# A change to a kernel

A Trainium2 kernel in raw Bass. Each change is traced through the code before it is run; then its result is given, and at the end why.

## The inputs

From the reference program:

~~~python
kernel_name = 'mk_gps_d1_gnn_r8_a1f707'
~~~

The reference program's inputs, by name, type and shape:

~~~text
x: float32 [1250, 512]
src: int32 [40000]
dst: int32 [40000]
edge_attr_20: float32 [40000, 20]
edge_attr_3: float32 [40000, 3]
edge_weight: float32 [40000]
L0_gnn_W_in2f_s: float32 [128, 128]
L0_gnn_W_in2f_v: float32 [128, 128]
L0_gnn_Wf1: float32 [20, 128]
L0_gnn_bf1: float32 [128]
L0_gnn_Wf2: float32 [128, 768]
L0_gnn_bf2: float32 [768]
L0_gnn_W1_s: float32 [256, 128]
L0_gnn_W1_v: float32 [256, 128]
L0_gnn_W2_s: float32 [128, 128]
L0_gnn_W2_v: float32 [128, 128]
L0_mix_Wq: float32 [512, 512]
L0_mix_bq: float32 [512]
L0_mix_Wk: float32 [512, 512]
L0_mix_bk: float32 [512]
L0_mix_Wv: float32 [512, 512]
L0_mix_bv: float32 [512]
L0_mix_Wo: float32 [512, 512]
L0_mix_bo: float32 [512]
L0_mix_gamma: float32 [512]
L0_mix_beta: float32 [512]
L0_ffn_router_w: float32 [8, 512]
L0_ffn_w_gate: float32 [8, 512, 1024]
L0_ffn_w_up: float32 [8, 512, 1024]
L0_ffn_w_down: float32 [8, 1024, 512]
~~~

## The kernel

This version passes the check below. Parts that the changes do not touch are left out, as marked.

~~~python
from contextlib import ExitStack
import concourse.bass as bass
from concourse import mybir
import numpy as np
F32 = mybir.dt.float32
BF16 = mybir.dt.bfloat16
I32 = mybir.dt.int32
U32 = mybir.dt.uint32
ALU = mybir.AluOpType
ACT = mybir.ActivationFunctionType
AX = mybir.AxisListType
P = 128
N, D = 1250, 512
# ... lines 14 to 27 stand in the diff
NB = NG * TS
assert N <= W * NB
# ... lines 30 to 35 left out
SMAX = (MAXIT + 1) * NS // TS
SCOLS = -(-SMAX // P)
ZB = 3
# ... lines 39 to 44 stand in the diff
GT = P // GR
ZG = -(-(NB + 1) * GT // P)
ZR = NB * GR // P
ZI = ZG + ZR
H = 8
EX, HID = 8, 1024
HM = HID // P
BLK = 128
NBLK = 2 * N // BLK + EX
# ... lines 54 to 56 left out
Y1 = float(np.sqrt(3.0 / (4.0 * np.pi)))
# ... lines 58 to 60 left out
C_ID, C_TRI, C_IOTA = 0, P, 2 * P
# ... lines 62 to 76 stand in the diff
    c[:, C_TRI:C_TRI + P] = np.triu(np.ones((P, P)), 1)
# ... lines 78 to 87 stand in the diff
    pick = c[:, C_PICK:C_REACH].reshape(P, ZI, NB)
    for d in range(ZI):
        b = d * (P // GT) + p // GT if d < ZG else (d - ZG) * (P // GR) + p // GR
        pick[p[b < NB], d, b[b < NB]] = 1.0
        c[:, C_REACH + d] = p % GT * GR if d < ZG else GR - 1 - p % GR
        spare = NT * GT + d * P + p if d < ZG else (NT + ZG * GR + d - ZG) * P + p
        own = p % GT if d < ZG else p % GR
        if d < ZG:
            spare = np.where(b == NB, own, spare)
        c[:, C_SPARE + d], c[:, C_OWN + d] = spare, own - spare
    for b in range(NB):
        c[b, C_SEL + b] = c[P // 2 + b, C_SEL + b] = 1.0
    c[:, C_COL + NB - 1] = c[:, C_COL + NB - 1 + P // 2] = 1.0
    return c
class Chain:
    def __init__(self, eng, sem):
        self.eng, self.sem, self.n = eng, sem, 0
    def __call__(self, ins):
        self.n += 1
        ins.then_inc(self.sem, 1)
        self.eng.wait_ge(self.sem, self.n)
def gps_layer(nc, t, out):
    ctx = ExitStack()
    with ctx:
        def sb(name, shape, dt=F32):
            return ctx.enter_context(nc.sbuf_tensor(name, shape, dt))
        def sem(name):
            return ctx.enter_context(nc.semaphore(name))
        table = nc.dram_tensor("node_table", (N, D), F32, kind="Internal").ap()
        edge_list = nc.dram_tensor("edge_list", ((NT + ZG * GR + ZR) * P, RECW), F32, kind="Internal").ap()
        z_rows = nc.dram_tensor("z_rows", (N, D), F32, kind="Internal").ap()
        slot_token = nc.dram_tensor("slot_token", ((NBLK + 1) * BLK, 1), I32, kind="Internal").ap()
# ... lines 120 to 126 stand in the diff
        mv = sb("mv", [P, NC_, 2])
        rstd = sb("rstd", [P, NC_])
        small = sb("small", [P, 4])
        st_group = sb("st_group", [1, SCOLS * P], I32)
        scratch = sb("scratch", [P, TS * SCOLS * P])
        st_tile = scratch[0:1, :].bitcast(I32).rearrange("p (j s) -> p j s", j=TS)
# ... lines 133 to 147 left out
        load_c = sem("load_c")
# ... lines 149 to 173 stand in the diff
            picked = sbi("picked", [P, ZI, NB])
            tail, tail_r, tail_ok = sbi("tail", [P, ZI]), sbi("tail_r", [P, ZI]), sbi("tail_ok", [P, ZI])
            tail_i, rest_i, zero_at = sbi("tail_i", [P, ZI], I32), sbi("rest_i", [P, ZI], I32), sbi("zero_at", [P, ZI], I32)
# ... lines 177 to 179 left out
            tile0, tile1 = sbi("tile0", [P, NG, TS]), sbi("tile1", [P, NG, TS])
            spread = sbi("spread", [P, TS, NG])
# ... lines 182 to 190 stand in the diff
            eq = sbi("eq", [P, 2, QC, W])
# ... lines 192 to 194 left out
            bf2, brow = ks[:3, 0, :], ks[:3, 1, :]
            xT = sbi("xT", [P, DJ, N])
            xn = sbi("xn", [P, NC_, D])
            wq, wk, wv, wo = (sbi(n, [P, DJ, D]) for n in ("wq", "wk", "wv", "wo"))
            rows = sbi("rows", [P, 5, D])
            bq = sbi("bq", [P, DJ])
            vs = sbi("vs", [P, 2, DJ, P + 2])
            den = sbi("den", [P, 2, H])
# ... lines 203 to 211 stand in the diff
            member_s, cast_s, col_mm, counted, tile_mm, based, diag_s, row_mm = (sem(n_) for n_ in (
# ... lines 213 to 226 stand in the diff
            load_m, zeros_out = sem("load_m"), sem("zero_rows_out")
            k_mm, v_mm, k_biased, v_rows, k_exp, ks_rows, kv_mm, kvb_s = (sem(n_) for n_ in (
# ... lines 229 to 232 left out
            nchain, mchain, achain = sem("norm_chain"), sem("mix_chain"), sem("mix_chain_a")
# ... lines 234 to 240 stand in the diff
            NORM_AT = {8: (0, 1), 9: (2, 3), 10: (4, 5), 11: (6, 7), 12: (8, 9)}
# ... lines 242 to 252 left out
            assert PROJ_END <= NQ
# ... lines 254 to 271 stand in the diff
                        sp.dma_start(bf2[k:k + 1, :], t["bf2"]).then_inc(load_e, 16)
                    sp.dma_start(w_in[:, 0, :], t["L0_gnn_W_in2f_s"]).then_inc(load_w, 16)
                    sp.dma_start(w_in[:, 1, :], t["L0_gnn_W_in2f_v"]).then_inc(load_w, 16)
# ... lines 275 to 277 left out
                    sp.dma_start(w2[:, 0, :], t["L0_gnn_W2_s"]).then_inc(load_w, 16)
                    sp.dma_start(w2[:, 1, :], t["L0_gnn_W2_v"]).then_inc(load_w, 16)
                    sp.dma_start(routw[:], t["routw"]).then_inc(load_w, 16)
                    sp.dma_start(wk[:], t["wk"]).then_inc(load_m, 16)
                    sp.dma_start(wv[:], t["wv"]).then_inc(load_m, 16)
                    for i, n in enumerate(("bk", "bv", "bo", "gamma", "beta")):
                        sp.dma_start(rows[:, i, :], t[n].to_broadcast([P, D])).then_inc(load_m, 16)
# ... lines 285 to 287 left out
                    sp.wait_ge(zeros_made, 1)
# ... lines 289 to 326 stand in the diff
                    pool.wait_ge(zeros_made, 1)
# ... lines 328 to 331 left out
                    for u in range(NQ):
                        if u == 0:
                            pool.wait_ge(placed_cols, 1)
# ... lines 335 to 341 stand in the diff
                                out=edge_list, out_offset=bass.IndirectOffsetOnAxis(ap=place[:n_, c:c + 1].bitcast(U32), axis=0),
# ... lines 343 to 364 stand in the diff
                        if c == 0:
                            pe.wait_ge(pos_read, 2 * NB)
                            pe.wait_ge(tabs_done, 1)
                        if c >= 2:
                            pe.wait_ge(turned_copied, c - 1)
                        for j in range(DJ):
                            src = xn[:CR, c, 0:P] if j == 0 else xn[:CR, c, P + j - 1:D:3]
                            ins = nc.tensor.transpose(bank[c % 2][:, j * CR:(j + 1) * CR], src, const[:CR, C_ID:C_ID + CR])
                        ins.then_inc(pe_s, 1)
                    def table_rows(c):
# ... lines 375 to 384 stand in the diff
                        if c == 0:
# ... lines 386 to 388 left out
                        for j in range(DJ):
                            ins = nc.tensor.matmul(bank[c % 2][:CR, :], xT[:, j, c * CR:(c + 1) * CR], wk[:, j, :],
# ... lines 391 to 402 stand in the diff
                        pe.wait_ge(v_rows, c + 1)
# ... lines 404 to 445 left out
                        ins.then_inc(p_mm, 1)
# ... lines 447 to 460 stand in the diff
                        position(b, b, 0, CC)
# ... lines 462 to 475 stand in the diff
                        if u - 1 in TURN_AT:
# ... lines 477 to 491 left out
                        if u - 1 in PROJ_AT:
# ... lines 493 to 508 stand in the diff
                            act.wait_ge(zeroed, 16 * ZI)
# ... lines 510 to 512 left out
                    def copy_table(c):
# ... lines 514 to 520 stand in the diff
                            act.wait_ge(table_out[c], 16 * (NC_ // 2))
                        else:
                            act.wait_ge(ks_rows, c - 1)
                        nc.scalar.activation(ke[:CR, c % 2, :], kt_[:CR, c % 2, :], ACT.Relu, scale=-1.0).then_inc(achain, 1)
                        act.wait_ge(achain, c + 1)
                        nc.scalar.activation(ke[:CR, c % 2, :], ke[:CR, c % 2, :], ACT.Exp, scale=-1.0).then_inc(k_exp, 1)
# ... lines 527 to 537 left out
                    def copy_o(c):
# ... lines 539 to 543 left out
                        nc.scalar.copy(aoT[:, c % 2, :, :], bank[2][:, 0:DJ * CR].rearrange("p (j n) -> p j n", j=DJ)).then_inc(o_turned, 1)
                    def root(c):
                        r = rstd[:CR, c:c + 1]
                        act.wait_ge(mvar, c + 1)
                        nc.scalar.activation(r, r, ACT.Ln).then_inc(mlog, 1)
                        act.wait_ge(mlog, c + 1)
# ... lines 550 to 569 stand in the diff
                            act.wait_ge(root_ln, 1)
                            nc.scalar.activation(rstd[:CR, :], rstd[:CR, :], ACT.Exp, scale=-0.5).then_inc(root_done, 1)
# ... lines 572 to 584 left out
                def _(dve):
# ... lines 586 to 610 stand in the diff
                                                       ALU.subtract, ALU.max).then_inc(x_read, 1)
                    def position(n_, b, c0, c1):
                        dve.wait_ge(pos_mm, n_ + 1)
# ... lines 614 to 620 stand in the diff
# ... lines 621 to 645 left out
                        nc.vector.tensor_tensor(tb[:, 0:TS, :].rearrange("p j s -> p s j"), t_lo[:], t_hi[:], ALU.mult).then_inc(tabs_s, 1)
                    def keys(c):
# ... lines 648 to 650 left out
                        nc.vector.tensor_tensor(kt_[:CR, c % 2, :], bank[c % 2][:CR, :], rows[:CR, 0, :], ALU.add).then_inc(k_biased, 1)
                    def values(c):
# ... lines 653 to 659 stand in the diff
# ... lines 660 to 706 left out
                    def mixed(c):
                        yy = y[:CR, c % 2, :]
                        dve.wait_ge(mroot, c + 1)
                        mlink(nc.vector.tensor_scalar(yy, yy, mv[:CR, c, 0:1], rstd[:CR, c:c + 1], ALU.subtract, ALU.mult))
# ... lines 711 to 736 stand in the diff
# ... lines 737 to 739 left out
# ... lines 740 to 771 stand in the diff
# ... lines 772 to 799 left out
# ... lines 800 to 807 stand in the diff
# ... lines 808 to 1229 left out
        with ExitStack() as inner:
            def sbi(name, shape, dt=F32):
                return inner.enter_context(nc.sbuf_tensor(name, shape, dt))
# ... lines 1233 to 1241 left out
            with nc.Block() as block:
# ... lines 1243 to 1246 left out
                def _(sp):
                    with sp.Fori(0, EX // 2 - 1) as e2:
                        for u in range(2):
                            end = sp.value_load(starts[0:1, bass.ds(e2 * 2 + (u + 1), 1)], min_val=1, max_val=NBLK)
# ... lines 1251 to 1264 left out
                def _(pe):
# ... lines 1266 to 1273 left out
                    with pe.Fori(0, EX // 2) as e2:
                        for u in range(2):
                            first = pe.value_load(starts[0:1, bass.ds(e2 * 2 + u, 1)], min_val=0, max_val=NBLK)
                            end = pe.value_load(starts[0:1, bass.ds(e2 * 2 + (u + 1), 1)], min_val=1, max_val=NBLK)
# ... lines 1278 to 1360 left out
def kernel(**inputs):
    import concourse.bacc as bacc
# ... lines 1363 to 1386 stand in the diff
        "wq": _by_component(a["L0_mix_Wq"]), "wk": _by_component(a["L0_mix_Wk"]), "wv": _by_component(a["L0_mix_Wv"]),
        "wo": np.ascontiguousarray(a["L0_mix_Wo"].reshape(DJ, P, D).transpose(1, 0, 2)),
        "bq": np.ascontiguousarray(a["L0_mix_bq"].reshape(DJ, P).T),
# ... lines 1390 to 1396 stand in the diff
# ... lines 1397 to 1405 left out
~~~

## The check

Each version is built for the chip and then run in the instruction-level simulator with its race detector on. The run must end, and the outputs must be finite and agree with the reference within bounds. A version can fail by a data race, a semaphore race, a deadlock, NaN or inf, wrong values, a read of memory that it has not written, or a refusal by the build. The simulator fills memory that was never written with NaN and refuses most reads of bytes that still belong to an earlier tile.

## Change 1, to the kernel above

~~~diff
--- before.py
+++ after.py
@@ -14,14 +14,17 @@
 NC_, CR = 10, 125
 DJ = D // P
 E = 40000
-EC = 313
+EP, EC = 125, 320
+assert EP * EC == E
 EF = E // P
 ELAST = E - EF * P
-assert EC == EF + 1 and 0 < ELAST < P
-EM = 320
+EK = EF + 1
+assert 0 < ELAST < P and EK <= EC
 QC = 4
-NQ = -(-EC // QC)
+NQ = -(-EK // QC)
 FG = 4
+GC = FG * QC
+NF = -(-NQ // FG)
 W = 32
 NG = -(-N // P)
 TS = P // W
@@ -39,6 +42,8 @@
 YB = 10
 SC = 16
 R = 20
+REC = 32
+RC, RONE, RY = 20, 21, 24
 RO, RDST, RECW = P, 2 * P, 2 * P + 4
 NT = E // P + 1 + NB + 1
 GR = 16
@@ -62,15 +67,15 @@
 C_REV = C_IOTA + NB
 C_ONE = C_REV + EX
 C_TILE = C_ONE + P
-NCONST = C_TILE + SCOLS
-C_TRI2 = 0
+NKEEP = C_TILE + SCOLS
+C_TRI2 = NKEEP
 C_PICK = C_TRI2 + P
 C_REACH = C_PICK + ZI * NB
 C_SPARE = C_REACH + ZI
 C_OWN = C_SPARE + ZI
 C_SEL = C_OWN + ZI
 C_COL = C_SEL + NB
-NSORT = C_COL + P + NB - 1
+NCONST = C_COL + P + NB - 1
 def constants():
     c = np.zeros((P, NCONST), np.float32)
     c[:, C_ID:C_ID + P] = np.eye(P)
@@ -78,10 +83,7 @@
     c[:, C_IOTA:C_IOTA + NB] = np.arange(NB)
     c[:, C_REV:C_REV + EX] = EX - np.arange(EX)
     c[:, C_ONE:C_ONE + P] = 1.0
-    c[:, C_TILE:] = np.arange(P)[:, None] + P * np.arange(SCOLS)
-    return c
-def sort_constants():
-    c = np.zeros((P, NSORT), np.float32)
+    c[:, C_TILE:NKEEP] = np.arange(P)[:, None] + P * np.arange(SCOLS)
     half = np.triu(np.ones((P // 2, P // 2)), 1)
     c[:P // 2, C_TRI2:C_TRI2 + P // 2] = c[P // 2:, C_TRI2 + P // 2:C_TRI2 + P] = half
     p = np.arange(P)
@@ -120,7 +122,7 @@
         y_rows = nc.dram_tensor("y_rows", (NBLK * BLK, D), F32, kind="Internal").ap()
         psum = ctx.enter_context(nc.psum_tensor("psum", [P, 8 * 512], F32))
         bank = [psum[:, i * 512:(i + 1) * 512] for i in range(8)]
-        const = sb("const", [P, NCONST])
+        const = sb("const", [P, NKEEP])
         ident = const[:, C_ID:C_ID + P]
         xrow = sb("xrow", [P, NC_, D])
         stats = sb("stats", [P, NC_, 6])
@@ -149,25 +151,24 @@
         load_x = sem("load_x")
         load_e = sem("load_e")
         load_s = sem("load_s")
-        load_r = sem("load_r")
         load_f = sem("load_f")
         load_w = sem("load_w")
         with ExitStack() as inner:
             def sbi(name, shape, dt=F32):
                 return inner.enter_context(nc.sbuf_tensor(name, shape, dt))
-            to_i = sbi("to_i", [P, EC], I32)
-            sconst = sbi("sconst", [P, NSORT])
-            at_i = sbi("at_i", [P, EC], I32)
-            at_f = sbi("at_f", [P, EC])
-            bk = sbi("bk", [P, EC], BF16)
-            from_i = sbi("from_i", [P, EC], I32)
-            member_ = sbi("member", [P, NB * EM], BF16)
-            member = member_[:].rearrange("p (b t) -> p b t", b=NB)[:, :, 0:EC]
+            to_i = sbi("to_i", [P, EK], I32)
+            sconst = sbi("sconst", [P, NCONST - NKEEP])
+            at_i = sbi("at_i", [P, EK], I32)
+            at_f = sbi("at_f", [P, EK])
+            bk = sbi("bk", [P, EK], BF16)
+            from_i = sbi("from_i", [P, EK], I32)
+            member_ = sbi("member", [P, NB * EC], BF16)
+            member = member_[:].rearrange("p (b t) -> p b t", b=NB)[:, :, 0:EK]
             cum = to_i[:].bitcast(F32)
             base_i = at_i
-            base = sbi("base", [P, EC], BF16)
-            place_f = sbi("place_f", [P, 2, EC])
-            place = sbi("place", [P, EC], I32)
+            base = sbi("base", [P, EK], BF16)
+            place_f = sbi("place_f", [P, 2, EK])
+            place = sbi("place", [P, EK], I32)
             tri_b, sel_b, col_b = sbi("tri_b", [P, P], BF16), sbi("sel_b", [P, NB], BF16), sbi("col_b", [P, P + NB - 1], BF16)
             cnt_i, nt, off, end = sbi("edges_i", [P, 1], I32), sbi("nt", [P, 1]), sbi("off", [P, 1]), sbi("end", [P, 1])
             diag = sbi("diag", [P // 2, 3, NB])
@@ -182,9 +183,9 @@
             tb = sbi("tb", [P, TS + 1, SCOLS])
             t_lo, t_hi = sbi("t_lo", [P, SCOLS, TS]), sbi("t_hi", [P, SCOLS, TS])
             half = sbi("half", [P, 1])
-            geo = sbi("geo", [P, 6, EC])
-            vec, wgt, rn, rsq = geo[:, 0:3, :], geo[:, 3, :], geo[:, 4, :], geo[:, 5, :]
-            cc = sbi("cc", [P, EC, TS])
+            raw = sbi("raw", [P, 2, GC, REC])
+            rsq, rn, rc = sbi("rsq", [P, GC, 3]), sbi("rn", [P, 2, GC]), sbi("rc", [P, GC])
+            cc = sbi("cc", [P, 2, GC, TS])
             wf1 = sbi("wf1", [P, QC * P])
             fT = sbi("fT", [P, 2, FG, P])
             soft = sbi("soft", [P, 2, QC * P])
@@ -203,9 +204,8 @@
             spare = member_[:].bitcast(F32)
             qT = spare[:, 0:DJ * N].rearrange("p (m n) -> p m n", m=DJ)
             ke = spare[:, DJ * N:DJ * N + 2 * D].rearrange("p (a d) -> p a d", a=2)
-            geo_ = geo[:].rearrange("p a t -> p (a t)")
-            kt_ = geo_[:, 0:2 * D].rearrange("p (a d) -> p a d", a=2)
-            kvb = geo_[:, 2 * D:2 * D + DJ * (P + 2)].rearrange("p (g d) -> p g d", g=DJ)
+            kt_ = sbi("kt_", [P, 2, D])
+            kvb = sbi("kvb", [P, DJ, P + 2])
             zeros = xT[:].rearrange("p m n -> p (m n)")[:, 0:GR * RECW]
             qe, tab, y, ao = ke, ke, ks, kt_
             aoT = vs[:].rearrange("p a g d -> p (a g d)")[:, 0:2 * DJ * CR].rearrange("p (a j n) -> p a j n", a=2, j=DJ)
@@ -213,14 +213,15 @@
                 "member_done", "constants_cast", "counts_mm", "tiles_counted", "tile_starts_mm", "bases_done", "diagonals", "rows_mm"))
             pos_mm, pos_read, placed_cols, zero_idx, zeros_made, zeroed = (sem(n_) for n_ in (
                 "positions_mm", "positions_read", "places_done", "zero_rows_found", "tail_zeros", "tail_zeros_out"))
-            chain_p, sq_done, len_ln, len_root, inv_len, cc_done, half_done = (sem(n_) for n_ in (
-                "unit_vectors", "squares_done", "length_log", "length_root", "inverse_length", "factors_done", "half_done"))
+            raw_in = [sem("edges_in0"), sem("edges_in1")]
+            cleared, wf1_clear, one_done, raw_turned, f_done, sq_done, len_ln, inv_len, cc_done= (sem(n_) for n_ in (
+                "inputs_cleared", "radial_weights_cleared", "ones_column", "edges_turned", "edges_copied",
+                "squares_done", "length_log", "inverse_length", "factors_done"))
             tabs_s, tabs_mm, tabs_done, bias_z = sem("tables_found"), sem("tables_mm"), sem("tables_done"), sem("bias_cleared")
-            q_in = [sem("radial_in0"), sem("radial_in1")]
             quad_mm, quad_exp, capped, quad_ln, x_read, hot_done = (sem(n_) for n_ in (
                 "radial_mm", "radial_exp", "radial_capped", "radial_ln", "records_made", "onehots_done"))
             placed = [sem(f"records_placed{i}") for i in range(3)]
-            chain = sem("sort_chain")
+            chain, gchain = sem("sort_chain"), sem("weights_chain")
             var_ready, root_ln, root_done, mean_s, pe_s = (sem(n_) for n_ in ("var_ready", "norm_log", "norm_root", "norm_done", "turned"))
             turned_copied, table_mm, table_copied, table_out = (
                 sem("turned_copied"), sem("table_mm"), sem("table_copied"), [sem("table_out0"), sem("table_out1")])
@@ -234,7 +235,9 @@
             QS = [(m, n0, nn) for m in range(DJ) for n0, nn in COLS]
             HP = bank[6:8]
             CC, MM = 64, 5
-            RING = 5
+            PB, TQ = (bank[0], bank[1], bank[2], bank[4]), bank[3]
+            TAB = (bank[0], bank[1], bank[2], bank[4], bank[5])
+            RING = len(PB)
             POS_AT = {u: range((u - 1) * 4, u * 4) for u in range(1, 11)}
             STAT_AT = {2: (0, 1), 3: (2, 3), 4: (4, 5), 5: (6, 7), 6: (8, 9)}
             ROOT_AT = 7
@@ -254,18 +257,29 @@
             with nc.Block() as block:
                 @block.sync
                 def _(sp):
-                    sp.dma_start(to_i[:], t["src"]).then_inc(load_s, 16)
-                    sp.dma_start(sconst[:], t["sort_consts"]).then_inc(load_c, 16)
-                    sp.dma_start(const[:], t["consts"]).then_inc(load_c, 16)
-                    sp.dma_start(vec[:], t["vector"]).then_inc(load_r, 16)
-                    sp.dma_start(wgt[:], t["weight"]).then_inc(load_r, 16)
-                    sp.dma_start(wf1[:], t["wf1"]).then_inc(load_f, 16)
-                    def radial(g):
-                        n_ = min(FG, NQ - g * FG)
-                        sp.dma_start(fT[:, g % 2, 0:n_, :], t["radial"][:, g * FG:g * FG + n_, :]).then_inc(q_in[g % 2], 16)
-                    radial(0)
-                    sp.dma_start(from_i[:], t["dst"]).then_inc(load_e, 16)
-                    radial(1)
+                    flat = lambda n: t[n].rearrange("p t -> (p t)")
+                    main = lambda n: flat(n)[0:P * EF].rearrange("(p t) -> p t", t=EF)
+                    last = lambda n: flat(n)[P * EF:E].rearrange("(p t) -> p t", t=1)
+                    rows_ = t["records"].rearrange("p t r -> (p t) r")
+                    sp.dma_start(to_i[:, 0:EF], main("src")).then_inc(load_s, 16)
+                    sp.wait_ge(cleared, 1)
+                    sp.dma_start(to_i[:ELAST, EF:EK], last("src")).then_inc(load_s, 16)
+                    sp.dma_start(sconst[:], t["consts"][:, NKEEP:]).then_inc(load_c, 16)
+                    sp.dma_start(const[:], t["consts"][:, 0:NKEEP]).then_inc(load_c, 16)
+                    def edges(g):
+                        c0, n_ = g * GC, min(GC, EF - g * GC)
+                        sp.dma_start(raw[:, g % 2, 0:n_, :], rows_[0:P * EF, :].rearrange("(p t) r -> p t r", t=EF)[:, c0:c0 + n_, :]).then_inc(raw_in[g % 2], 16)
+                        if c0 + n_ == EF:
+                            sp.dma_start(raw[:ELAST, g % 2, n_, :], rows_[P * EF:E, :]).then_inc(raw_in[g % 2], 16)
+                    sp.wait_ge(cleared, 2)
+                    edges(0)
+                    edges(1)
+                    sp.wait_ge(wf1_clear, 1)
+                    for j in range(QC):
+                        sp.dma_start(wf1[j * W:j * W + R, j * P:(j + 1) * P], t["L0_gnn_Wf1"]).then_inc(load_f, 16)
+                        sp.dma_start(wf1[j * W + RONE:j * W + RONE + 1, j * P:(j + 1) * P], t["bf1"].rearrange("p o -> o p")).then_inc(load_f, 16)
+                    sp.dma_start(from_i[:, 0:EF], main("dst")).then_inc(load_e, 16)
+                    sp.dma_start(from_i[:ELAST, EF:EK], last("dst")).then_inc(load_e, 16)
                     for c in range(NC_):
                         sp.dma_start(xrow[:CR, c, :], t["x"][c * CR:(c + 1) * CR, :]).then_inc(load_x, 16)
                     for k in range(3):
@@ -289,38 +303,25 @@
                     for b in range(MINBLK, NBLK):
                         sp.dma_start(y_rows[b * BLK:(b + 1) * BLK, :], zeros[:, 0:D]).then_inc(zeros_out, 16)
                     for u in range(NQ):
-                        if u % FG == 0 and FG < u + FG < NQ:
-                            g = u // FG + 1
-                            sp.wait_ge(quad_mm, (g - 1) * FG)
-                            radial(g)
+                        if u % FG == 3 and u // FG + 2 < NF:
+                            g = u // FG + 2
+                            sp.wait_ge(raw_turned, g - 1)
+                            sp.wait_ge(cc_done, g - 1)
+                            edges(g)
                         if u - 2 in TURN_AT:
                             c = TURN_AT[u - 2]
                             sp.wait_ge(table_copied, c + 1)
                             sp.dma_start(table[c * CR:(c + 1) * CR, :], tab[:CR, c % 2, :]).then_inc(table_out[c % 2], 16)
-                    sp.wait_ge(load_e, 16 * 4)
+                    sp.wait_ge(load_e, 16 * 5)
                     sp.wait_ge(load_w, 16 * 8)
                     sp.wait_ge(load_m, 16 * 10)
                     for i in range(2):
                         sp.wait_ge(table_out[i], 16 * (NC_ // 2))
                 @block.gpsimd
                 def _(pool):
-                    link = Chain(pool, chain_p)
-                    nc.gpsimd.memset(half[:], 0.5).then_inc(half_done, 1)
+                    nc.gpsimd.memset(half[:], 0.5)
+                    nc.gpsimd.memset(wf1[:], 0.0).then_inc(wf1_clear, 1)
                     nc.gpsimd.memset(zeros, 0.0).then_inc(zeros_made, 1)
-                    pool.wait_ge(load_r, 16 * 2)
-                    link(nc.gpsimd.tensor_tensor(rn[:], vec[:, 0, :], vec[:, 0, :], ALU.mult))
-                    for i in (1, 2):
-                        link(nc.gpsimd.tensor_tensor(rsq[:], vec[:, i, :], vec[:, i, :], ALU.mult))
-                        ins = nc.gpsimd.tensor_tensor(rn[:], rn[:], rsq[:], ALU.add)
-                        if i == 1:
-                            link(ins)
-                    ins.then_inc(sq_done, 1)
-                    nc.gpsimd.tensor_copy(cc[:, :, 0], wgt[:])
-                    pool.wait_ge(inv_len, 1)
-                    link(nc.gpsimd.tensor_tensor(rn[:], rn[:], wgt[:], ALU.mult))
-                    for i in range(3):
-                        ins = nc.gpsimd.tensor_tensor(cc[:, :, 1 + i], vec[:, i, :], rn[:], ALU.mult)
-                    ins.then_inc(cc_done, 1)
                     nc.gpsimd.memset(ones3[:], 1.0)
                     nc.gpsimd.memset(bias3[:], 0.0).then_inc(bias_z, 1)
                     pool.wait_ge(zero_idx, 1)
@@ -335,7 +336,7 @@
                         if u == CC // QC:
                             pool.wait_ge(placed_cols, 2)
                         pool.wait_ge(x_read, u + 1)
-                        for j in range(min(QC, EC - u * QC)):
+                        for j in range(min(QC, EK - u * QC)):
                             c = u * QC + j
                             n_ = P if c < EF else ELAST
                             nc.gpsimd.indirect_dma_start(
@@ -343,22 +344,31 @@
                                 in_=rec[:n_, u % 3, j, :], in_offset=None).then_inc(placed[u % 3], 16)
                     pool.wait_ge(zeroed, 16 * ZI)
                     for i in range(3):
-                        pool.wait_ge(placed[i], 16 * sum(min(QC, EC - u * QC) for u in range(i, NQ, 3)))
+                        pool.wait_ge(placed[i], 16 * sum(min(QC, EK - u * QC) for u in range(i, NQ, 3)))
                 @block.tensor
                 def _(pe):
                     def quad(u):
                         g = u // FG
-                        pe.wait_ge(q_in[g % 2], 16 * (g // 2 + 1))
+                        pe.wait_ge(f_done, g + 1)
+                        k_ = W * min(QC, EK - u * QC)
                         if u == 0:
-                            pe.wait_ge(load_f, 16)
+                            pe.wait_ge(load_f, 16 * 2 * QC)
                         if u >= 2:
                             pe.wait_ge(x_read, u - 1)
-                        nc.tensor.matmul(HP[u % 2][:], fT[:, g % 2, u % FG, :], wf1[:], start=True, stop=True).then_inc(quad_mm, 1)
+                        nc.tensor.matmul(HP[u % 2][:, 0:k_ * P // W], fT[:k_, g % 2, u % FG, :], wf1[:k_, 0:k_ * P // W], start=True, stop=True).then_inc(quad_mm, 1)
+                    def turn_edges(g):
+                        pe.wait_ge(one_done, g + 1)
+                        if g >= 1:
+                            pe.wait_ge(f_done, g)
+                        for i in range(min(FG, NQ - g * FG)):
+                            n_ = min(QC, EK - (g * FG + i) * QC)
+                            ins = nc.tensor.transpose(TQ[:W * n_, i * P:(i + 1) * P], raw[:, g % 2, i * QC:i * QC + n_, :].rearrange("p t r -> p (t r)"), ident)
+                        ins.then_inc(raw_turned, 1)
                     def position(n_, b, c0, c1):
                         if n_ >= RING:
                             pe.wait_ge(pos_read, n_ - RING + 1)
-                        nc.tensor.matmul(bank[n_ % RING][:, 0:c1 - c0], tri_b[:], member[:, b, c0:c1], start=True, stop=False)
-                        nc.tensor.matmul(bank[n_ % RING][:, 0:c1 - c0], sel_b[:, b:b + 1].to_broadcast([P, P]), base[:, c0:c1],
+                        nc.tensor.matmul(PB[n_ % RING][:, 0:c1 - c0], tri_b[:], member[:, b, c0:c1], start=True, stop=False)
+                        nc.tensor.matmul(PB[n_ % RING][:, 0:c1 - c0], sel_b[:, b:b + 1].to_broadcast([P, P]), base[:, c0:c1],
                                          start=False, stop=True).then_inc(pos_mm, 1)
                     def turn_x(c):
                         pe.wait_ge(mean_s, c + 1)
@@ -375,10 +385,10 @@
                         pe.wait_ge(turned_copied, c + 1)
                         if c == 0:
                             pe.wait_ge(load_w, 16 * 8)
-                        if c >= 2:
-                            pe.wait_ge(table_copied, c - 1)
+                        if c >= 1:
+                            pe.wait_ge(table_copied, c)
                         for j in range(DJ):
-                            ins = nc.tensor.matmul(bank[2 + c % 2][:CR, j * P:(j + 1) * P], xT[:, j, c * CR:(c + 1) * CR],
+                            ins = nc.tensor.matmul(bank[2][:CR, j * P:(j + 1) * P], xT[:, j, c * CR:(c + 1) * CR],
                                                    w_in[:, min(j, 1), :], start=True, stop=True)
                         ins.then_inc(table_mm, 1)
                     def keys(c):
@@ -391,12 +401,12 @@
                                                    start=(j == 0), stop=(j == DJ - 1))
                         ins.then_inc(k_mm, 1)
                     def values(c):
-                        if c < 2:
+                        if c == 0:
                             pe.wait_ge(table_copied, NC_)
                         else:
-                            pe.wait_ge(v_rows, c - 1)
+                            pe.wait_ge(v_rows, c)
                         for j in range(DJ):
-                            ins = nc.tensor.matmul(bank[2 + c % 2][:CR, :], xT[:, j, c * CR:(c + 1) * CR], wv[:, j, :],
+                            ins = nc.tensor.matmul(bank[2][:CR, :], xT[:, j, c * CR:(c + 1) * CR], wv[:, j, :],
                                                    start=(j == 0), stop=(j == DJ - 1))
                         ins.then_inc(v_mm, 1)
                     def kv_sums(c):
@@ -447,14 +457,15 @@
                     pe.wait_ge(cast_s, 1)
                     for b in range(NB):
                         pe.wait_ge(member_s, b + 1)
-                        ins = nc.tensor.matmul(bank[MM][:, 0:EC], col_b[:, NB - 1 - b:NB - 1 - b + P], member[:, b, :],
+                        ins = nc.tensor.matmul(bank[MM][:, 0:EK], col_b[:, NB - 1 - b:NB - 1 - b + P], member[:, b, :],
                                                start=(b == 0), stop=(b == NB - 1))
                     ins.then_inc(col_mm, 1)
                     pe.wait_ge(counted, 1)
-                    nc.tensor.matmul(bank[MM][:, 320:321], sconst[:, C_TRI2:C_TRI2 + P], nt[:], start=True, stop=True).then_inc(tile_mm, 1)
+                    nc.tensor.matmul(bank[MM][:, 320:321], sconst[:, C_TRI2 - NKEEP:C_TRI2 - NKEEP + P], nt[:], start=True, stop=True).then_inc(tile_mm, 1)
                     pe.wait_ge(diag_s, 1)
                     nc.tensor.matmul(bank[MM][:, 328:328 + 3 * NB], const[:P // 2, C_ONE:C_ONE + P], diag[:].rearrange("p a b -> p (a b)"),
                                      start=True, stop=True).then_inc(row_mm, 1)
+                    turn_edges(0)
                     quad(0)
                     pe.wait_ge(based, 1)
                     for b in range(NB):
@@ -462,14 +473,16 @@
                     for u in range(NQ):
                         if u:
                             quad(u)
+                        if u % FG == 2 and u // FG + 1 < NF:
+                            turn_edges(u // FG + 1)
                         for b in POS_AT.get(u, ()):
-                            position(NB + b, b, CC, EC)
+                            position(NB + b, b, CC, EK)
                         if u == TABS_AT:
                             pe.wait_ge(tabs_s, 1)
                             pe.wait_ge(pos_read, 2 * NB)
                             for k in range(TS + 1):
                                 for j in range(SCOLS):
-                                    ins = nc.tensor.matmul(bank[k][0:1, j * P:(j + 1) * P], tb[:, k, j:j + 1], ident, start=True, stop=True)
+                                    ins = nc.tensor.matmul(TAB[k][0:1, j * P:(j + 1) * P], tb[:, k, j:j + 1], ident, start=True, stop=True)
                             ins.then_inc(tabs_mm, 1)
                         if u in TURN_AT:
                             turn_x(TURN_AT[u])
@@ -493,16 +506,31 @@
                             project(PROJ_AT[u - 1])
                 @block.scalar
                 def _(act):
+                    def lengths(g):
+                        act.wait_ge(sq_done, g + 1)
+                        nc.scalar.activation(rn[:, g % 2, :], rn[:, g % 2, :], ACT.Ln).then_inc(len_ln, 1)
+                        act.wait_ge(len_ln, g + 1)
+                        nc.scalar.activation(rn[:, g % 2, :], rn[:, g % 2, :], ACT.Exp, scale=-0.5).then_inc(inv_len, 1)
+                    def copy_edges(g):
+                        act.wait_ge(raw_turned, g + 1)
+                        if g >= 2:
+                            act.wait_ge(quad_mm, (g - 1) * FG)
+                        n_ = min(FG, NQ - g * FG)
+                        if g == NF - 1:
+                            nc.scalar.copy(fT[:W, g % 2, n_ - 1, :], TQ[:W, (n_ - 1) * P:n_ * P])
+                            n_ -= 1
+                        nc.scalar.copy(fT[:, g % 2, 0:n_, :], TQ[:, 0:n_ * P].rearrange("p (i e) -> p i e", e=P)).then_inc(f_done, 1)
                     def exponent(u):
+                        n_ = P * min(QC, EK - u * QC)
                         act.wait_ge(quad_mm, u + 1)
                         if u >= 2:
                             act.wait_ge(x_read, u - 1)
-                        nc.scalar.activation(soft[:, u % 2, :], HP[u % 2][:], ACT.Exp).then_inc(quad_exp, 1)
+                        nc.scalar.activation(soft[:, u % 2, 0:n_], HP[u % 2][:, 0:n_], ACT.Exp).then_inc(quad_exp, 1)
                     def logarithm(u):
                         act.wait_ge(capped, u + 1)
                         if u == 0:
-                            act.wait_ge(half_done, 1)
-                        nc.scalar.activation(soft[:, u % 2, :], soft[:, u % 2, :], ACT.Ln, scale=0.5, bias=half[:, 0:1]).then_inc(quad_ln, 1)
+                            act.wait_ge(wf1_clear, 1)
+                        nc.scalar.activation(soft[:, u % 2, 0:P * min(QC, EK - u * QC)], soft[:, u % 2, 0:P * min(QC, EK - u * QC)], ACT.Ln, scale=0.5, bias=half[:, 0:1]).then_inc(quad_ln, 1)
                     def copy_x(c):
                         act.wait_ge(pe_s, c + 1)
                         if c == 0:
@@ -514,7 +542,7 @@
                         act.wait_ge(table_mm, c + 1)
                         if c >= 2:
                             act.wait_ge(table_out[c % 2], 16 * (c // 2))
-                        nc.scalar.mul(tab[:CR, c % 2, :], bank[2 + c % 2][:CR, :], float(P) ** -0.5).then_inc(table_copied, 1)
+                        nc.scalar.mul(tab[:CR, c % 2, :], bank[2][:CR, :], float(P) ** -0.5).then_inc(table_copied, 1)
                     def key_exp(c):
                         act.wait_ge(k_biased, c + 1)
                         if c < 2:
@@ -550,20 +578,20 @@
                         nc.scalar.activation(r, r, ACT.Exp, scale=-0.5).then_inc(mroot, 1)
                     nc.scalar.preload_act_table_set("natural_log_exp_and_others")
                     act.wait_ge(load_c, 16 * 2)
-                    nc.scalar.copy(col_b[:], sconst[:, C_COL:C_COL + P + NB - 1])
+                    nc.scalar.copy(col_b[:], sconst[:, C_COL - NKEEP:C_COL - NKEEP + P + NB - 1])
                     nc.scalar.copy(tri_b[:], const[:, C_TRI:C_TRI + P])
-                    nc.scalar.copy(sel_b[:], sconst[:, C_SEL:C_SEL + NB]).then_inc(cast_s, 1)
-                    act.wait_ge(sq_done, 1)
-                    nc.scalar.activation(rn[:], rn[:], ACT.Ln).then_inc(len_ln, 1)
-                    act.wait_ge(len_ln, 1)
-                    nc.scalar.activation(rn[:], rn[:], ACT.Exp, scale=-0.5).then_inc(len_root, 1)
-                    act.wait_ge(len_root, 1)
-                    nc.scalar.mul(rn[:], rn[:], Y1).then_inc(inv_len, 1)
+                    nc.scalar.copy(sel_b[:], sconst[:, C_SEL - NKEEP:C_SEL - NKEEP + NB]).then_inc(cast_s, 1)
+                    lengths(0)
+                    copy_edges(0)
                     for u in range(NQ + 1):
                         if u < NQ:
                             exponent(u)
                         if u >= 1:
                             logarithm(u - 1)
+                        if u % FG == 1 and u // FG + 1 < NF:
+                            lengths(u // FG + 1)
+                        if u % FG == 2 and u // FG + 1 < NF:
+                            copy_edges(u // FG + 1)
                         if u == ROOT_AT:
                             act.wait_ge(var_ready, 1)
                             nc.scalar.activation(rstd[:CR, :], rstd[:CR, :], ACT.Ln).then_inc(root_ln, 1)
@@ -586,25 +614,47 @@
                     link = Chain(dve, chain)
                     nlink = Chain(dve, nchain)
                     mlink = Chain(dve, mchain)
+                    glink = Chain(dve, gchain)
+                    def weights_a(g):
+                        n_ = min(GC, EK - g * GC)
+                        dve.wait_ge(raw_in[g % 2], 16 * (g // 2 + 1) + (16 if g == NF - 1 else 0))
+                        r = raw[:, g % 2]
+                        nc.vector.memset(r[:, 0:n_, RONE], 1.0).then_inc(one_done, 1)
+                        if g >= 2:
+                            dve.wait_ge(cc_done, g - 1)
+                        glink(nc.vector.tensor_tensor(rsq[:, 0:n_], r[:, 0:n_, RY:RY + 3], r[:, 0:n_, RY:RY + 3], ALU.mult))
+                        nc.vector.tensor_reduce(rn[:, g % 2, 0:n_], rsq[:, 0:n_], AX.X, ALU.add).then_inc(sq_done, 1)
+                    def weights_b(g):
+                        n_ = min(GC, EK - g * GC)
+                        r = raw[:, g % 2, 0:n_]
+                        if g >= 2:
+                            dve.wait_ge(hot_done, (g - 1) * FG)
+                        nc.vector.tensor_copy(cc[:, g % 2, 0:n_, 0], r[:, :, RC])
+                        dve.wait_ge(inv_len, g + 1)
+                        glink(nc.vector.scalar_tensor_tensor(rc[:, 0:n_], rn[:, g % 2, 0:n_], Y1, r[:, :, RC], ALU.mult, ALU.mult))
+                        nc.vector.tensor_tensor(cc[:, g % 2, 0:n_, 1:4], r[:, :, RY:RY + 3], rc[:, 0:n_].unsqueeze(2).to_broadcast([P, n_, 3]),
+                                                ALU.mult).then_inc(cc_done, 1)
                     def cap(u):
                         iota = const[:, C_IOTA:C_IOTA + W].unsqueeze(1)
-                        n_ = min(QC, EC - u * QC)
+                        n_ = min(QC, EK - u * QC)
                         if u >= 2:
                             dve.wait_ge(hot_done, u - 1)
                         nc.vector.tensor_tensor(eq[:, u % 2, 0:n_], iota.to_broadcast([P, n_, W]),
                                                 at_f[:, u * QC:u * QC + n_].unsqueeze(2).to_broadcast([P, n_, W]), ALU.is_equal)
                         dve.wait_ge(quad_exp, u + 1)
-                        nc.vector.tensor_scalar(soft[:, u % 2, :], soft[:, u % 2, :], 1e13, None, ALU.min).then_inc(capped, 1)
+                        nc.vector.tensor_scalar(soft[:, u % 2, 0:n_ * P], soft[:, u % 2, 0:n_ * P], 1e13, None, ALU.min).then_inc(capped, 1)
                     def record(u):
-                        n_ = min(QC, EC - u * QC)
+                        n_ = min(QC, EK - u * QC)
                         if u >= 3:
                             dve.wait_ge(placed[u % 3], 16 * QC * (u // 3))
                         r = rec[:, u % 3, 0:n_]
                         nc.vector.tensor_copy(r[:, :, RDST].bitcast(I32), from_i[:, u * QC:u * QC + n_])
                         dve.wait_ge(capped, u + 1)
+                        if u % FG == 0:
+                            dve.wait_ge(cc_done, u // FG + 1)
                         nc.vector.tensor_tensor(r[:, :, RO:RDST].rearrange("p j (v w) -> p j v w", v=4),
                                                 eq[:, u % 2, 0:n_].unsqueeze(2).to_broadcast([P, n_, 4, W]),
-                                                cc[:, u * QC:u * QC + n_, :].unsqueeze(3).to_broadcast([P, n_, 4, W]), ALU.mult).then_inc(hot_done, 1)
+                                                cc[:, u // FG % 2, u % FG * QC:u % FG * QC + n_, :].unsqueeze(3).to_broadcast([P, n_, 4, W]), ALU.mult).then_inc(hot_done, 1)
                         dve.wait_ge(quad_ln, u + 1)
                         nc.vector.scalar_tensor_tensor(r[:, :, 0:P], HP[u % 2][:, 0:n_ * P].rearrange("p (j f) -> p j f", j=n_), LOG2,
                                                        soft[:, u % 2, 0:n_ * P].rearrange("p (j f) -> p j f", j=n_),
@@ -614,7 +664,7 @@
                         if n_ >= 2:
                             dve.wait_ge(pos_read, n_ - 1)
                         nc.vector.copy_predicated(place_f[:, n_ % 2, c0:c1], member[:, b, c0:c1].bitcast(mybir.dt.uint16),
-                                                  bank[n_ % RING][:, 0:c1 - c0]).then_inc(pos_read, 1)
+                                                  PB[n_ % RING][:, 0:c1 - c0]).then_inc(pos_read, 1)
                     def tables():
                         dve.wait_ge(row_mm, 1)
                         link(nc.vector.tensor_copy(nrow[:].rearrange("p a b -> p (a b)"), bank[MM][:, 328:328 + 3 * NB]))
@@ -653,7 +703,7 @@
                         dve.wait_ge(v_mm, c + 1)
                         if c >= 2:
                             dve.wait_ge(kv_mm, c - 1)
-                        nc.vector.tensor_tensor(vs[:CR, c % 2, :, 0:P], bank[2 + c % 2][:CR, :].rearrange("p (g d) -> p g d", g=DJ),
+                        nc.vector.tensor_tensor(vs[:CR, c % 2, :, 0:P], bank[2][:CR, :].rearrange("p (g d) -> p g d", g=DJ),
                                                 rows[:CR, 1, :].rearrange("p (g d) -> p g d", g=DJ), ALU.add).then_inc(v_rows, 1)
                         dve.wait_ge(k_exp, c + 1)
                         nc.vector.scalar_tensor_tensor(ks[:CR, c % 2, :], kt_[:CR, c % 2, :], 0.0, ke[:CR, c % 2, :],
@@ -711,26 +761,30 @@
                         mlink(nc.vector.tensor_tensor(yy, yy, rows[:CR, 3, :], ALU.mult))
                         mlink(nc.vector.tensor_tensor(yy, yy, rows[:CR, 4, :], ALU.add))
                         mlink(nc.vector.tensor_tensor(xrow[:CR, c, :], xrow[:CR, c, :], yy, ALU.add))
+                    nc.vector.memset(to_i[:, EF:EK], 0).then_inc(cleared, 1)
+                    nc.vector.memset(raw[:], 1.0).then_inc(cleared, 1)
+                    nc.vector.memset(from_i[:, EF:EK], 0)
                     nc.vector.memset(rec[:, :, :, RDST:], 0.0)
                     link(nc.vector.memset(place_f[:], 0.0))
-                    dve.wait_ge(load_s, 16)
+                    dve.wait_ge(load_s, 16 * 2)
                     link(nc.vector.tensor_scalar(at_i[:], to_i[:], float(DIV_M), None, ALU.mult))
                     link(nc.vector.tensor_scalar(at_i[:], at_i[:], DIV_S, None, ALU.arith_shift_right))
                     link(nc.vector.scalar_tensor_tensor(bk[:], at_i[:], float(-NB), to_i[:], ALU.mult, ALU.add))
-                    link(nc.vector.memset(bk[ELAST:, EF:EC], -1.0))
+                    link(nc.vector.memset(bk[ELAST:, EF:EK], -1.0))
                     for b in range(NB):
                         nc.vector.tensor_scalar(member[:, b, :], bk[:], float(b), None, ALU.is_equal).then_inc(member_s, 1)
                     nc.vector.tensor_copy(at_f[:], at_i[:])
+                    weights_a(0)
                     dve.wait_ge(load_c, 16 * 2)
                     dve.wait_ge(col_mm, 1)
-                    col = bank[MM][:, 0:EC]
+                    col = bank[MM][:, 0:EK]
                     link(nc.vector.tensor_tensor_scan(cum, col, place_f[:, 0, :], 0.0, ALU.add, ALU.max))
-                    link(nc.vector.tensor_scalar(cnt_i[:], cum[:, EC - 1:EC], float(P - 1), None, ALU.add))
+                    link(nc.vector.tensor_scalar(cnt_i[:], cum[:, EK - 1:EK], float(P - 1), None, ALU.add))
                     link(nc.vector.tensor_scalar(cnt_i[:], cnt_i[:], P.bit_length() - 1, None, ALU.arith_shift_right))
                     nc.vector.tensor_copy(nt[:], cnt_i[:]).then_inc(counted, 1)
                     dve.wait_ge(tile_mm, 1)
                     link(nc.vector.tensor_scalar(off[:], bank[MM][:, 320:321], float(P), float(P), ALU.mult, ALU.add))
-                    nc.vector.tensor_tensor(end[:], off[:], cum[:, EC - 1:EC], ALU.add)
+                    nc.vector.tensor_tensor(end[:], off[:], cum[:, EK - 1:EK], ALU.add)
                     link(nc.vector.scalar_tensor_tensor(base_i[:], cum[:], off[:, 0:1], col, ALU.add, ALU.subtract))
                     for k, v in enumerate((nt, off, end)):
                         ins = nc.vector.tensor_scalar(diag[:, k, :], const[:P // 2, C_ID:C_ID + NB], v[:P // 2, 0:1], None, ALU.mult)
@@ -740,32 +794,36 @@
                     nc.vector.tensor_copy(base[:], base_i[:]).then_inc(based, 1)
                     dve.wait_ge(row_mm, 1)
                     er_ = bank[MM][:, 328 + 2 * NB:328 + 3 * NB].unsqueeze(1).to_broadcast([P, ZI, NB])
-                    link(nc.vector.tensor_tensor(picked[:], sconst[:, C_PICK:C_PICK + ZI * NB].rearrange("p (d b) -> p d b", b=NB), er_, ALU.mult))
+                    link(nc.vector.tensor_tensor(picked[:], sconst[:, C_PICK - NKEEP:C_PICK - NKEEP + ZI * NB].rearrange("p (d b) -> p d b", b=NB), er_, ALU.mult))
                     link(nc.vector.tensor_reduce(tail[:], picked[:], AX.X, ALU.add))
                     link(nc.vector.tensor_copy(tail_i[:], tail[:]))
                     nc.vector.tensor_scalar(rest_i[:, 0:ZG], tail_i[:, 0:ZG], P - 1, None, ALU.bitwise_and)
                     link(nc.vector.tensor_scalar(rest_i[:, ZG:], tail_i[:, ZG:], GR - 1, None, ALU.bitwise_and))
                     link(nc.vector.tensor_copy(tail_r[:], rest_i[:]))
-                    link(nc.vector.tensor_tensor(tail_ok[:], sconst[:, C_REACH:C_REACH + ZI], tail_r[:], ALU.is_ge))
+                    link(nc.vector.tensor_tensor(tail_ok[:], sconst[:, C_REACH - NKEEP:C_REACH - NKEEP + ZI], tail_r[:], ALU.is_ge))
                     link(nc.vector.scalar_tensor_tensor(tail_ok[:], tail_r[:], 0.0, tail_ok[:], ALU.is_gt, ALU.mult))
                     link(nc.vector.tensor_tensor(tail[:, 0:ZG], tail[:, 0:ZG], tail_r[:, 0:ZG], ALU.subtract))
                     link(nc.vector.tensor_scalar(tail[:, 0:ZG], tail[:, 0:ZG], 1.0 / GR, None, ALU.mult))
-                    link(nc.vector.tensor_tensor(tail[:], tail[:], sconst[:, C_OWN:C_OWN + ZI], ALU.add))
+                    link(nc.vector.tensor_tensor(tail[:], tail[:], sconst[:, C_OWN - NKEEP:C_OWN - NKEEP + ZI], ALU.add))
                     link(nc.vector.tensor_tensor(tail[:], tail[:], tail_ok[:], ALU.mult))
-                    nc.vector.tensor_tensor(zero_at[:], tail[:], sconst[:, C_SPARE:C_SPARE + ZI], ALU.add).then_inc(zero_idx, 1)
+                    nc.vector.tensor_tensor(zero_at[:], tail[:], sconst[:, C_SPARE - NKEEP:C_SPARE - NKEEP + ZI], ALU.add).then_inc(zero_idx, 1)
+                    weights_b(0)
                     for b in range(NB):
                         position(b, b, 0, CC)
                     dve.wait_ge(pos_read, NB)
                     nc.vector.tensor_tensor(place[:, 0:CC], place_f[:, 0, 0:CC], place_f[:, 1, 0:CC], ALU.add).then_inc(placed_cols, 1)
-                    dve.wait_ge(cc_done, 1)
-                    dve.wait_ge(load_e, 16 * 4)
+                    dve.wait_ge(load_e, 16 * 5)
                     for u in range(NQ + 1):
                         if u < NQ:
                             cap(u)
                         if u >= 1:
                             record(u - 1)
+                        if u % FG == 0 and u // FG + 1 < NF:
+                            weights_a(u // FG + 1)
+                        if u % FG == 2 and u // FG + 1 < NF:
+                            weights_b(u // FG + 1)
                         for b in POS_AT.get(u, ()):
-                            position(NB + b, b, CC, EC)
+                            position(NB + b, b, CC, EK)
                         if u - 1 in POS_AT and u not in POS_AT:
                             dve.wait_ge(pos_read, 2 * NB)
                             nc.vector.tensor_tensor(place[:, CC:], place_f[:, 0, CC:], place_f[:, 1, CC:], ALU.add).then_inc(placed_cols, 1)
@@ -800,8 +858,8 @@
                         if u == TABS_AT:
                             dve.wait_ge(tabs_mm, 1)
                             for j in range(TS):
-                                nc.vector.tensor_copy(st_tile[:, j, :], bank[j][0:1, 0:SCOLS * P])
-                            nc.vector.tensor_scalar(st_group[:], bank[TS][0:1, 0:SCOLS * P], float(NG - 1), None, ALU.min).then_inc(tabs_done, 1)
+                                nc.vector.tensor_copy(st_tile[:, j, :], TAB[j][0:1, 0:SCOLS * P])
+                            nc.vector.tensor_scalar(st_group[:], TAB[TS][0:1, 0:SCOLS * P], float(NG - 1), None, ALU.min).then_inc(tabs_done, 1)
                         if u in K_AT:
                             keys(K_AT[u])
                         if u in V_AT:
@@ -1363,24 +1421,14 @@
     from concourse.bass_utils import run_bass_kernel_spmd
     a = {k: np.asarray(v) for k, v in inputs.items()}
     f32 = a["edge_weight"].dtype
-    def columns(v, fill):
-        w = np.full((P, EC) + v.shape[1:], fill, v.dtype)
-        w[:, :EF] = v[:P * EF].reshape((P, EF) + v.shape[1:])
-        w[:ELAST, EF] = v[P * EF:]
-        return w
-    radial = np.zeros((P, NQ * QC, W), f32)
-    radial[:, :EC, :R] = columns(a["edge_attr_20"], 0)
-    radial[:, :EC, R] = 1.0
-    wf1 = np.zeros((QC, W, QC, P), f32)
-    for j in range(QC):
-        wf1[j, :R, j], wf1[j, R, j] = a["L0_gnn_Wf1"], a["L0_gnn_bf1"]
+    records = np.concatenate([a["edge_attr_20"], a["edge_weight"][:, None], np.zeros((E, 3), f32), a["edge_attr_3"],
+                              np.zeros((E, REC - RY - 3), f32)], axis=1)
     four = lambda w: np.ascontiguousarray(np.stack([w[:, 0, :, 0], w[:, 1, :, 0], w[:, 1, :, 1], w[:, 0, :, 1]], axis=1).reshape(w.shape[0], D))
     host = {
-        "consts": constants(), "sort_consts": sort_constants(), "x": a["x"], "radial": radial.reshape(P, NQ, QC * W).transpose(2, 1, 0),
-        "src": columns(a["src"], 0), "dst": columns(a["dst"], 0), "weight": columns(a["edge_weight"], 0),
-        "vector": columns(a["edge_attr_3"], 1).transpose(0, 2, 1), "wf1": wf1.reshape(P, QC * P),
+        "consts": constants(), "x": a["x"], "records": records.reshape(EP, EC, REC),
+        "src": a["src"].reshape(EP, EC), "dst": a["dst"].reshape(EP, EC),
         "token_cols": np.ascontiguousarray(np.arange(N, dtype=np.int32).reshape(NC_, CR).T),
-        "bf2": four(a["L0_gnn_bf2"][:4 * P].reshape(1, 2, P, 2)),
+        "bf1": a["L0_gnn_bf1"].reshape(P, 1), "bf2": four(a["L0_gnn_bf2"][:4 * P].reshape(1, 2, P, 2)),
         "wf2": four(a["L0_gnn_Wf2"][:, :4 * P].reshape(P, 2, P, 2)),
         "w1s": np.ascontiguousarray(a["L0_gnn_W1_s"].reshape(P, 2, P)), "w1v": np.ascontiguousarray(a["L0_gnn_W1_v"].reshape(P, 2, P)),
         "routw": np.ascontiguousarray(a["L0_ffn_router_w"].T.reshape(DJ, P, EX).transpose(1, 0, 2)),
@@ -1390,7 +1438,7 @@
     }
     for n in ("bk", "bv", "bo", "gamma", "beta"):
         host[n] = a["L0_mix_" + n].reshape(1, D)
-    for n in ("L0_gnn_W_in2f_s", "L0_gnn_W_in2f_v", "L0_gnn_W2_s", "L0_gnn_W2_v",
+    for n in ("L0_gnn_W_in2f_s", "L0_gnn_W_in2f_v", "L0_gnn_Wf1", "L0_gnn_W2_s", "L0_gnn_W2_v",
               "L0_ffn_w_gate", "L0_ffn_w_up", "L0_ffn_w_down"):
         host[n] = a[n]
     nc = bacc.Bacc("TRN2", target_bir_lowering=False, num_devices=1)
~~~

### Trace

1. The hunks in order.
- Constants: EP=125, EC=320, EK=EF+1, GC=16, NF. With E=40000: EF=312, ELAST=64, EK=313, NQ=79, NF=20. REC=32, RC=20, RONE=21, RY=24.
- `sort_consts` folds into `consts`, sconst columns are shifted by NKEEP, and `const` is [P, NKEEP].
- Tiles become EK wide. `geo` goes; `raw`, `rsq`, `rn`, `rc`, a two-slot `cc`, `kt_` and `kvb` come.
- Semaphores: load_r, q_in, chain_p, len_root and half_done go; raw_in, cleared, wf1_clear, one_done, raw_turned, f_done and gchain come.
- Banks: PB=(0,1,2,4), TQ=3, TAB=(0,1,2,4,5), RING=4.
- SP: src, dst and records load in a main and a last part; wf1 is built by 8 DMAs; edges(g) are prefetched.
- Pool: geometry arithmetic removed, wf1 cleared.
- PE: turn_edges, narrower last quad, table and value rows on bank 2 only.
- ACT: lengths, copy_edges. DVE: weights_a/b, new memsets.
- Host: raw records instead of padded and transposed arrays.

2. Space per partition. Removed: geo 6*313*4=7512 and cc 5008, in all 12520. Added: raw 4096, rsq 192, rn 128, rc 64, cc 512, kt_ 4096, kvb 2080, in all 11168. The total shrinks by 1352 bytes. `member_` keeps 320 columns per b.

3. Are the constants still found? C_TRI2=NKEEP, and sconst is loaded from `t["consts"][:, NKEEP:]` with width NCONST-NKEEP. Each use (TRI2, SEL, COL, PICK, REACH, OWN, SPARE) subtracts NKEEP. `C_TILE:NKEEP` limits the tile columns. Correct.

4. Record loads. g=0: columns 0..15. g=18: 288..303. g=19: c0=304, n_=8, so c0+n_=312 and the extra DMA writes `raw[:64, 1, 8, :]`. raw_in[1] receives ten main increments and one extra, 176; weights_a(19) waits 16*10+16=176. Partitions 64.. of that column hold g=17's finite records. Their edges are never scattered, since `n_ = P if c < EF else ELAST`. Reuse of a raw slot waits raw_turned>=g-1 and cc_done>=g-1, the two last readers of group g-2.

5. Does the radial product keep its meaning? The transpose puts record r of column j in row j*32+r. wf1 has Wf1 in rows j*32..+19 and the bias in row j*32+21. RONE is set to 1 before one_done, and rows 20 and 22..31 meet zeros from the Pool memset, which wf1_clear orders before the DMAs. load_f waits 16*8=128, and 8 DMAs bring it. For u=78, k_=32 and the output is 128 columns; ACT, cap and record all narrow to 128. copy_edges(19) copies `TQ[:W, 256:384]` separately, then two full blocks. No unwritten PSUM is read.

6. Could the new waits form a cycle? Start: DVE weights_a(0) needs edges(0), which SP issues after cleared>=2, DVE's second memset. ACT lengths(0) follows sq_done. PE turn_edges(0) comes after row_mm, whose diag_s DVE gives before weights_b(0). ACT copy_edges(0) then feeds quad(0). Middle, group g+1: weights_a at DVE u=4g, lengths at ACT 4g+1, turn_edges at PE 4g+2, copy_edges at ACT 4g+2, weights_b at DVE 4g+2, quad at 4g+4. Each need is met by an earlier trip. SP issues edges(g+1) at u=4g-1, and its table waits before that concern turns no later than 4g-4. The last turn is at u=74. No cycle in the printed lines.

7. Slot reuse. fT: copy_edges(g) waits quad_mm (g-1)*4, all quads of g-2. TQ: turn_edges(g) waits f_done g. cc: weights_b(g) waits hot_done (g-1)*4. record at each group's first u waits cc_done. rn: cc_done>=g-1. All closed by those lines.

8. Banks. position waits pos_read n_-4+1 for the ring of four. table_rows waits table_copied>=c, and values waits v_rows>=c, suiting the single bank 2. TAB[4] is bank 5, which DVE last reads in tables() before tabs_s. Whether kv_sums or project touch bank 3 stands in omitted lines.

9. `half` lost its own semaphore. Pool writes half, then wf1 with wf1_clear; each Q7 core does half's share before wf1's, and the increment needs all cores, so ACT's wait on wf1_clear covers it.

10. New memsets against DMAs. DVE order:
`memset(to_i[:, EF:EK], 0).then_inc(cleared, 1)`
`memset(raw[:], 1.0).then_inc(cleared, 1)`
`memset(from_i[:, EF:EK], 0)` with no increment.
to_i: `sp.wait_ge(cleared, 1)` stands before the last src DMA, and the main DMA covers columns 0..311 only. raw: `sp.wait_ge(cleared, 2)` stands before edges(0). Both are ordered.

11. What orders the from_i memset before `sp.dma_start(from_i[:ELAST, EF:EK], last("dst"))`? Both write column 312, partitions 0..63, 4 bytes each. SP's waits before that DMA are cleared>=1, cleared>=2 and wf1_clear>=1. cleared reaches 2 when the raw memset completes, one instruction before the from_i memset. wf1_clear comes from Pool, which has waited on nothing of DVE's. `edges(0)`, `edges(1)` and the wf1 DMAs are issues, not waits. The DVE instruction following has no increment either, and the next DVE increment, on chain, is not read by SP. So no happens-before path exists from the memset to the DMA, nor the other way: DVE waits load_e only much later. In time the DMA probably lands after the memset, with ten transfers issued between, but that is delay and not order. This is an unordered write against write.

12. Did the earlier version have this pair? There dst came padded in one DMA over all of from_i and nothing memset it, so the pair is new. In the usual timing the values would be right, but the detector judges order.

13. Forecast: shapes, counts and the wait graph hold where printed. The unordered pair in step 11 exists on every schedule and is met early, near the dst load. The expected failure is a data race on from_i column 312. The unseen use of bank 3 is a lesser risk of the same kind.

Verdict before the run: it fails with a data race (chance of passing: 11 in 100).

### Result

The version failed with a data race.

~~~text
RaceCondition: Single-core race (core 0)
WRITE(from_i) without proper synchronization with prior op WRITE(from_i) which is DVE instruction #3, but this WRITE is only synchronized with DVE instructions through #2. The current op is SDMA packets on HWDGE queue of SP (qSPDynamicHW) engines 0,1,2,3,4,5,6,7,8,9,10,11,12,13,14,15 (#15 on engine 0).
Prior Instruction I-3227 : DVE Memset out=[dt.int32@from_i_set+312:[[313, 128], [1, 1]]] mode=Const constant=0 
Current Instruction I-70 :  SP DMACopy out=[dt.int32@from_i_set+312:[[313, 64], [1, 1]]] in=[dt.int32@in_dst_set+39936:[[1, 64], [1, 1]]] queue=qSPDynamicHW mode=Copy oob_is_err=True cce_op=AluOpType.bypass single_packet=False ant_dge_precooked=False  update:S[load_e]+=16
~~~

## Trying a fix

Step 11 found this fault: DVE instruction #3 is the memset of `from_i[:, EF:EK]`, and "through #2" is what `cleared` at 2 proves. The memset needs its own count and SP a wait for it; the to_i and raw memsets already have both.

~~~diff
--- before.py
+++ after.py
@@ -280,4 +280,5 @@
                         sp.dma_start(wf1[j * W + RONE:j * W + RONE + 1, j * P:(j + 1) * P], t["bf1"].rearrange("p o -> o p")).then_inc(load_f, 16)
                     sp.dma_start(from_i[:, 0:EF], main("dst")).then_inc(load_e, 16)
+                    sp.wait_ge(cleared, 3)
                     sp.dma_start(from_i[:ELAST, EF:EK], last("dst")).then_inc(load_e, 16)
                     for c in range(NC_):
@@ -764,5 +765,5 @@
                     nc.vector.memset(to_i[:, EF:EK], 0).then_inc(cleared, 1)
                     nc.vector.memset(raw[:], 1.0).then_inc(cleared, 1)
-                    nc.vector.memset(from_i[:, EF:EK], 0)
+                    nc.vector.memset(from_i[:, EF:EK], 0).then_inc(cleared, 1)
                     nc.vector.memset(rec[:, :, :, RDST:], 0.0)
                     link(nc.vector.memset(place_f[:], 0.0))
~~~

`cleared` reaches 3 only after the from_i memset, so the last dst packets follow it. The three increments come from DVE in order, so the waits for 1 and 2 keep their meaning. DVE waits for nothing before these memsets, so the new wait adds no cycle, and no tile grows. The remaining risk is a fault that the early stop hid, chiefly bank 3 in the left-out lines of `kv_sums` or `project`. A pass is likelier than not. Chance of passing: 77 in 100.

The patched version passed the check.

The pass confirms that a third count of `cleared` and a wait for it order the memset before the last dst DMA, and that the check met no further fault; the patched version was not run on a chip. The patch cures the fault and keeps the whole change. It gives up only the freedom of that DMA, and of SP's later issues, to precede the memset.

## Why change 1 failed

Engines run in parallel and are ordered only through semaphores, as the Trainium skill's page "Trainium Architecture — The Big Picture" states. A DMA that overwrites another engine's write therefore needs a wait on its issuing queue whose count covers that write, directly or through another engine. Before the change one DMA filled the whole of `from_i` and no memset touched it.

On a chip nothing forces the order either, and a late memset would zero 64 destination indices. The memset follows `raw`'s directly, while the DMA stands behind eleven others, so actual harm is unlikely and was not run.

The trace in hindsight. Step 11 decided it, and step 12 rightly showed the pair is new. One count is false: step 11 says "ten transfers issued between". After `cleared` reaches 2, SP issues two edge loads, eight for `wf1` and the main `dst` part: eleven. The conclusion does not depend on it. The space sum (12520 less 11168, 1352 bytes), the count of 176 on `raw_in[1]` and the trip numbers of the groups in step 6 recount correctly. Step 6 is false where it says that each need is met by an earlier trip: `turn_edges` on PE and `copy_edges` on ACT both stand in trip 4g+2, so that need is met within the same trip. In the printed lines `turn_edges(g+1)` waits for nothing that `copy_edges(g+1)` gives, so this makes no cycle. The lesser risk of step 8, bank 3, rested on left-out lines; the patched version keeps that bank assignment and passes, which settles it for the simulator.

To carry over. When a padded load is replaced by a memset of the edge column plus a DMA that overwrites part of that column, check for each buffer that the memset comes no later on its engine than a compute instruction or drain whose increment the DMA's queue waits for, directly or through another engine.
